# A change to a kernel

A Trainium2 kernel in Tile for eight cores. Each change is traced through the code before it is run; then its result is given, and at the end why.

## The inputs

From the reference program:

~~~python
kernel_name = 'mk_xattn_ffn_d1_seqx_r4_9a0e3e'
~~~

The reference program's inputs, by name, type and shape, before any split over the cores:

~~~text
x: bfloat16 [1, 2048, 256]
ctx_512: bfloat16 [1, 1601, 128]
L0_xattn_Wq: bfloat16 [256, 256]
L0_xattn_Wkv: bfloat16 [512, 128]
L0_xattn_Wo: bfloat16 [256, 256]
L0_ffn_kernel_router_DE: bfloat16 [256, 8]
L0_ffn_kernel_gating_EDF: bfloat16 [8, 256, 512]
L0_ffn_kernel_up_EDF: bfloat16 [8, 256, 512]
L0_ffn_kernel_down_EFD: bfloat16 [8, 512, 256]
~~~

## The kernel

This version passes the check below.

~~~python
import contextlib
import numpy as np
import concourse.bass as bass
from concourse import mybir
from concourse.masks import make_identity
from concourse.kernels.custom_comms.mesh import tile_mesh_allgather_device
F32 = mybir.dt.float32
BF = mybir.dt.bfloat16
ACT = mybir.ActivationFunctionType
ALU = mybir.AluOpType
T = 256
QB = 64
NB = T // QB
S = 1601
NJ = 12
E = 8
FF = 512
def input_shard_spec():
    return {"x": (None, ("core_a", "core_b", "hbm"), None)}
def _consts():
    c = np.zeros((128, 436), np.float32)
    p = np.arange(128)
    c[:, 0] = (p // 16) % 2 == 0
    c[:, 1] = (p // 16) % 2 == 1
    for h in range(8):
        c[:, 2 + h] = p // 16 == h
        c[:, 18 + 8 + h] = p // 16 == h
    for h in range(16):
        c[h, 34 + h % 2] = 1.0
        a = 164 + (h // 2) * 34 + (h % 2) * 17
        c[h, a:a + 17] = 1.0
    c[:, 36:164] = np.eye(128)
    return c
def kernel(tc, ins, outs):
    nc = tc.nc
    x_d = ins["x"][0]
    z_d = ins["ctx_512"][0]
    wq_d, wkv_d, wo_d = ins["L0_xattn_Wq"], ins["L0_xattn_Wkv"], ins["L0_xattn_Wo"]
    wr_d = ins["L0_ffn_kernel_router_DE"]
    wg_d, wu_d, wd_d = (ins["L0_ffn_kernel_gating_EDF"], ins["L0_ffn_kernel_up_EDF"],
                        ins["L0_ffn_kernel_down_EFD"])
    out_d = outs[0][0]
    const_d = nc.inline_tensor(_consts(), name="kconsts")
    with contextlib.ExitStack() as st:
        cp = st.enter_context(tc.sbuf_pool(name="cp", bufs=1))
        wk = st.enter_context(tc.sbuf_pool(name="wk", bufs=2))
        ptp = st.enter_context(tc.sbuf_pool(name="ptp", bufs=8))
        ps_s = st.enter_context(tc.psum_pool(name="ps_s", bufs=2))
        ps_o = st.enter_context(tc.psum_pool(name="ps_o", bufs=1))
        ps_g = st.enter_context(tc.psum_pool(name="ps_g", bufs=2))
        ps_m = st.enter_context(tc.psum_pool(name="ps_m", bufs=1))
        ET = mybir.EngineType
        st.enter_context(tc.manual_schedule(engines={ET.PE, ET.Activation, ET.DVE}))
        cst = cp.tile([128, 436], F32, name="cst")
        x_sb = cp.tile([128, 2, 256], BF, name="x_sb")
        z_sb = cp.tile([128, 13, 128], BF, name="z_sb")
        z64 = cp.tile([128, 128], BF, name="z64")
        wkv_sb = cp.tile([128, 4, 128], BF, name="wkv_sb")
        wq_sb = cp.tile([128, 2, 256], BF, name="wq_sb")
        wo_sb = cp.tile([128, 2, 256], BF, name="wo_sb")
        xr = x_d.rearrange("(t p) d -> p t d", p=128)
        wkvr = wkv_d.rearrange("(o p) l -> p o l", p=128)
        nc.sync.dma_start(out=x_sb[:, 0], in_=xr[:, 0])
        nc.scalar.dma_start(out=wkv_sb[:, 0], in_=wkvr[:, 0])
        nc.sync.dma_start(out=z_sb[:, 0:4, :], in_=z_d[0:512, :].rearrange("(p j) l -> p j l", p=128))
        nc.scalar.dma_start(out=wq_sb[:], in_=wq_d.rearrange("(o p) i -> p o i", p=128))
        nc.sync.dma_start(out=cst[:, 0:36], in_=const_d[:, 0:36])
        nc.sync.dma_start(out=z_sb[:, 4:12, :], in_=z_d[512:1536, :].rearrange("(p j) l -> p j l", p=128))
        nc.sync.dma_start(out=wkv_sb[:, 1:4], in_=wkvr[:, 1:4])
        nc.sync.dma_start(out=x_sb[:, 1], in_=xr[:, 1])
        nc.sync.dma_start(out=z64[0:64, :], in_=z_d[1536:1600, :])
        nc.sync.dma_start(out=z64[64:128, :], in_=z_d[1536:1600, :])
        nc.sync.dma_start(out=z_sb[0:1, 12, :], in_=z_d[1600:1601, :])
        nc.sync.dma_start(out=cst[:, 36:436], in_=const_d[:, 36:436])
        nc.sync.dma_start(out=wo_sb[:], in_=wo_d.rearrange("(o p) i -> p o i", p=128))
        x_res = cp.tile([64, NB, 256], BF, name="x_res")
        nc.sync.dma_start(out=x_res[:], in_=x_d.rearrange("(b p) d -> p b d", p=64))
        wr_b = cp.tile([128, 2, 8], BF, name="wr_b")
        nc.sync.dma_start(out=wr_b[:], in_=wr_d.rearrange("(k p) e -> p k e", p=128))
        wg = cp.tile([128, E, 2, FF], BF, name="wg")
        wu = cp.tile([128, E, 2, FF], BF, name="wu")
        wd = cp.tile([128, E, 4, 256], BF, name="wd")
        for e in range(E):
            nc.sync.dma_start(out=wg[:, e], in_=wg_d[e].rearrange("(k p) f -> p k f", p=128))
            nc.sync.dma_start(out=wu[:, e], in_=wu_d[e].rearrange("(k p) f -> p k f", p=128))
            nc.sync.dma_start(out=wd[:, e], in_=wd_d[e].rearrange("(f p) d -> p f d", p=128))
        zz = cp.tile([128, 512], BF, name="zz")
        nc.vector.memset(zz[:], 0.0)
        def warm(n, w=512):
            dum = ps_g.tile([128, 512], F32, name="dum", tag="g")
            for _ in range(n):
                nc.tensor.matmul(dum[:, 0:w], zz[:, 0:128], zz[:, 0:w])
        warm(5)
        tb = cp.tile([1, 1], F32, name="tb")
        nc.scalar.activation(tb[:], zz[0:1, 0:1], ACT.Exp)
        identb = cp.tile([128, 128], BF, name="identb")
        make_identity(nc, identb[:])
        ident = cst[:, 36:164]
        nhalf = cp.tile([128, 2], F32, name="nhalf")
        nc.gpsimd.memset(nhalf[:], -0.5)
        onesb = cp.tile([64, 128], BF, name="onesb")
        nc.gpsimd.memset(onesb[:], 1.0)
        V = cp.tile([128, NJ, 16, 17], BF, name="V")
        VL = cp.tile([128, 4, 2, 34], BF, name="VL")
        v1r = cp.tile([1, 16, 17], BF, name="v1r")
        def rstd_of(mv, n, w, out):
            ve = wk.tile([128, 2], F32, name="ve")
            nc.vector.tensor_scalar(ve[0:n, 0:w], mv, 1e-5, None, ALU.add)
            nc.gpsimd.tensor_tensor(out, ve[0:n, 0:w], nhalf[0:n, 0:w], ALU.pow)
        vcopy = nc.vector.tensor_copy
        acopy = nc.scalar.copy
        xn = cp.tile([128, 2, 256], BF, name="xn")
        ln = []
        for t in range(2):
            st1 = cp.tile([128, 6], F32, name=f"st1{t}")
            mv1 = cp.tile([128, 2], F32, name=f"mv1{t}")
            rs1 = cp.tile([128, 1], F32, name=f"rs1{t}")
            ln.append((st1, mv1, rs1))
        def ln_a(t):
            st1, mv1, rs1 = ln[t]
            nc.vector.bn_stats(st1[:], x_sb[:, t, :])
            nc.vector.bn_aggr(mv1[:], st1[:])
            rstd_of(mv1[:, 1:2], 128, 1, rs1[:])
        def ln_b(t):
            st1, mv1, rs1 = ln[t]
            nc.vector.tensor_scalar(xn[:, t, :], x_sb[:, t, :], mv1[:, 0:1], rs1[:], ALU.subtract, ALU.mult)
        wkvT = cp.tile([128, 512], BF, name="wkvT")
        wqT = cp.tile([128, 2, 256], BF, name="wqT")
        zT = cp.tile([128, 13 * 128], BF, name="zT")
        zT1 = cp.tile([128, 1], BF, name="zT1")
        KT = [cp.tile([128, 13 * 128], BF, name=f"KT{u}") for u in range(2)]
        K1 = [cp.tile([128, 1], F32, name=f"K1{u}") for u in range(2)]
        xnT = cp.tile([128, 2, 256], BF, name="xnT")
        Qp = [cp.tile([128, 2, T], BF, name=f"Qp{u}") for u in range(2)]
        Qz = [cp.tile([128, 4, 2, 128], BF, name=f"Qz{u}") for u in range(2)]
        for u in range(2):
            nc.gpsimd.memset(Qz[u][:], 0.0)
        def ztrans(c, eng):
            pz = ps_g.tile([128, 512], BF, name="pz", tag="g")
            for i in range(4):
                nc.tensor.transpose(pz[:, i * 128:(i + 1) * 128], z_sb[:, 4 * c + i, :], identb[:])
            eng(zT[:, c * 512:(c + 1) * 512], pz[:])
        def kproj(u, c, eng):
            pk = ps_g.tile([128, 512], F32, name="pk", tag="g")
            nc.tensor.matmul(pk[:], wkvT[:, u * 128:(u + 1) * 128], zT[:, c * 512:(c + 1) * 512])
            eng(KT[u][:, c * 512:(c + 1) * 512], pk[:])
        def vproj(j0, eng):
            pv = ps_g.tile([128, 2, 256], F32, name="pv", tag="g")
            for i in range(2):
                nc.tensor.matmul(pv[:, i, :], zT[:, (j0 + i) * 128:(j0 + i + 1) * 128], wkvT[:, 256:512])
            eng(V[:, j0:j0 + 2, :, 0:16], pv[:].rearrange("p i (h d) -> p i h d", d=16))
        def xtrans(t):
            px = ps_g.tile([128, 2, 128], BF, name="px", tag="g")
            for k in range(2):
                nc.tensor.transpose(px[:, k, :], xn[:, t, k * 128:(k + 1) * 128], identb[:])
            vcopy(xnT[:, :, t * 128:(t + 1) * 128], px[:])
        def qproj(u, t, split):
            ts = slice(t * 128, (t + 1) * 128)
            pqq = ps_g.tile([128, 128], F32, name="pqq", tag="g")
            for k in range(2):
                nc.tensor.matmul(pqq[:], wqT[:, k, u * 128:(u + 1) * 128], xnT[:, k, ts],
                                 start=(k == 0), stop=(k == 1))
            nc.vector.tensor_scalar(Qp[u][:, 0, ts], pqq[:], cst[:, 0:1], None, ALU.mult)
            if split:
                nc.scalar.mul(Qp[u][:, 1, ts], pqq[:], cst[:, 1:2])
            else:
                nc.vector.tensor_scalar(Qp[u][:, 1, ts], pqq[:], cst[:, 1:2], None, ALU.mult)
            if t == 0:
                for g in range(4):
                    rs = slice(32 * g, 32 * g + 32)
                    nc.gpsimd.tensor_copy(Qz[u][rs, g], Qp[u][rs, :, 0:128])
        ln_a(0)
        pw = ps_g.tile([128, 128], BF, name="pw", tag="g")
        nc.tensor.transpose(pw[:], wkv_sb[:, 0, :], identb[:])
        acopy(wkvT[:, 0:128], pw[:])
        warm(1)
        pz = ps_g.tile([128, 512], BF, name="pz0", tag="g")
        for i in range(4):
            nc.tensor.transpose(pz[:, i * 128:(i + 1) * 128], z_sb[:, i, :], identb[:])
        acopy(zT[:, 0:256], pz[:, 0:256])
        ln_b(0)
        vcopy(zT[:, 256:512], pz[:, 256:512])
        pq = ps_g.tile([128, 2, 256], BF, name="pq", tag="g")
        for k in range(2):
            for o in range(2):
                nc.tensor.transpose(pq[:, k, o * 128:(o + 1) * 128], wq_sb[:, o, k * 128:(k + 1) * 128], identb[:])
        vcopy(wqT[:], pq[:])
        xtrans(0)
        pk = ps_g.tile([128, 512], F32, name="pk0", tag="g")
        for i in range(2):
            nc.tensor.matmul(pk[:, 256 * i:256 * i + 256], wkvT[:, 0:128], zT[:, 256 * i:256 * i + 256])
        acopy(KT[0][:, 0:512], pk[:])
        qproj(0, 0, False)
        nc.gpsimd.memset(V[:, :, :, 16:17], 1.0)
        nc.gpsimd.memset(VL[:], 0.0)
        nc.gpsimd.memset(VL[0:64, :, 0, :].rearrange("p g (a c) -> p g a c", a=2)[:, :, :, 16:17], 1.0)
        nc.gpsimd.memset(VL[64:128, :, 1, :].rearrange("p g (a c) -> p g a c", a=2)[:, :, :, 16:17], 1.0)
        nc.gpsimd.memset(v1r[:], 1.0)
        wr = cp.tile([128, 2, 8], F32, name="wr")
        nc.gpsimd.tensor_copy(wr[:], wr_b[:])
        woT = cp.tile([128, 2, 256], BF, name="woT")
        wops = []
        for o in range(2):
            for par in range(2):
                wop = cp.tile([128, 8, 16], BF, name=f"wop{o}{par}")
                nc.gpsimd.tensor_copy(wop[:], wo_sb[:, o, :].rearrange("p (r a d) -> p r a d", a=2, d=16)[:, :, par, :])
                wops.append(wop)
        V1 = cp.tile([16, 272], BF, name="V1")
        P1 = cp.tile([16, NB, 2, QB], BF, name="P1")
        kbs = [cp.tile([128, 16], BF, name=f"kb{u}") for u in range(2)]
        def wkv_rest():
            pw = ps_g.tile([128, 384], BF, name="pwr", tag="g")
            for o in range(3):
                nc.tensor.transpose(pw[:, o * 128:(o + 1) * 128], wkv_sb[:, o + 1, :], identb[:])
            vcopy(wkvT[:, 128:512], pw[:])
        def left_t():
            pz = ps_g.tile([128, 256], BF, name="pz3", tag="g")
            nc.tensor.transpose(pz[:, 0:128], z64[:], identb[:])
            nc.tensor.transpose(pz[:, 128:129], z_sb[0:1, 12, :], identb[0:1, 0:1])
            vcopy(zT[:, 1536:1664], pz[:, 0:128])
            vcopy(zT1[:], pz[:, 128:129])
        def left_k():
            for u in range(2):
                pk = ps_g.tile([128, 65], F32, name="pk3", tag="g")
                nc.tensor.matmul(pk[:, 0:64], wkvT[:, u * 128:(u + 1) * 128], zT[:, 1536:1600])
                nc.tensor.matmul(pk[:, 64:65], wkvT[:, u * 128:(u + 1) * 128], zT1[:])
                vcopy(KT[u][:, 1536:1600], pk[:, 0:64])
                vcopy(K1[u][:], pk[:, 64:65])
                nc.vector.tensor_scalar(kbs[u][:], cst[:, 2 + 16 * u:18 + 16 * u], K1[u][:], None, ALU.mult)
        def left_v():
            pv = ps_g.tile([128, 256], F32, name="pv3", tag="g")
            nc.tensor.matmul(pv[:], zT[:, 1536:1664], wkvT[:, 256:512])
            for u in range(2):
                sl = slice(64 * u, 64 * u + 64)
                for a in range(2):
                    vcopy(VL[sl, :, u, 17 * a:17 * a + 16],
                          pv[sl, 128 * u:128 * u + 128].rearrange("p (g a d) -> p g a d", a=2, d=16)[:, :, a, :])
        def left_v1():
            pv1 = ps_g.tile([1, 256], F32, name="pv1", tag="g")
            nc.tensor.matmul(pv1[:], zT1[:], wkvT[:, 256:512])
            vcopy(v1r[:, :, 0:16], pv1[:].rearrange("p (h d) -> p h d", d=16))
        def left_v1b():
            pv1b = ps_g.tile([16, 272], F32, name="pv1b", tag="g")
            nc.tensor.matmul(pv1b[:], onesb[0:1, 0:16], v1r[:].rearrange("p h d -> p (h d)"))
            nc.vector.tensor_tensor(V1[:], pv1b[:], cst[0:16, 164:436], ALU.mult)
        def wo_t(o):
            pw2 = ps_g.tile([128, 2, 128], BF, name="pw2", tag="g")
            for par in range(2):
                nc.tensor.transpose(pw2[:, par, :], wops[2 * o + par][:].rearrange("p r d -> p (r d)"), identb[:])
            vcopy(woT[:, :, o * 128:(o + 1) * 128], pw2[:])
        p1 = cp.tile([16, T], F32, name="p1")
        def key1_s():
            ps1 = ps_g.tile([16, 256], F32, name="ps1", tag="g")
            n = 0
            for u in range(2):
                for par in range(2):
                    nc.tensor.matmul(ps1[:], kbs[u][:], Qp[u][:, par, :], start=(n == 0), stop=(n == 3))
                    n += 1
            nc.scalar.activation(p1[:], ps1[:], ACT.Exp, scale=0.25)
            for par in range(2):
                nc.vector.tensor_scalar(P1[:, :, par, :], p1[:].rearrange("p (b q) -> p b q", b=NB),
                                        cst[0:16, 34 + par:35 + par], None, ALU.mult)
        def prologue_rest():
            for f in (lambda: ztrans(1, vcopy), wkv_rest, lambda: kproj(0, 1, vcopy), lambda: ztrans(2, vcopy),
                      lambda: kproj(0, 2, vcopy), lambda: vproj(0, vcopy), lambda: vproj(2, vcopy),
                      lambda: qproj(1, 0, False), lambda: kproj(1, 0, vcopy), lambda: vproj(4, vcopy),
                      lambda: vproj(6, vcopy), lambda: kproj(1, 1, vcopy), lambda: vproj(8, vcopy),
                      lambda: vproj(10, vcopy), left_t, lambda: kproj(1, 2, vcopy), lambda: ln_a(1),
                      left_k, lambda: ln_b(1), left_v, left_v1, lambda: xtrans(1), left_v1b,
                      lambda: qproj(0, 1, False), lambda: qproj(1, 1, False), lambda: wo_t(0), lambda: wo_t(1),
                      key1_s):
                f()
                yield
        def chain(b, o_ps, ctx):
            r = wk.tile([128, 8], F32, name="r")
            on = wk.tile([128, 8, 16], F32, name="on")
            for a in range(2):
                sl = slice(64 * a, 64 * a + 64)
                nc.vector.reciprocal(r[sl, :], o_ps[sl, :, 17 * a + 16])
                nc.vector.tensor_tensor(on[sl, :, :], o_ps[sl, :, 17 * a:17 * a + 16],
                                        r[sl, :].unsqueeze(2).to_broadcast([64, 8, 16]), ALU.mult)
            for _ in range(2):
                yield
            pt = ps_m.tile([128, 128], F32, name="pt", tag="m")
            nc.tensor.transpose(pt[:], on[:].rearrange("p r d -> p (r d)"), ident)
            oT = wk.tile([128, 2, 128], BF, name="oT")
            vcopy(oT[:, 0, :], pt[:])
            nc.vector.tensor_tensor(oT[:, 1, :], pt[:], oT[:, 0, :], ALU.subtract)
            for _ in range(2):
                yield
            pw3 = ps_m.tile([64, 256], F32, name="pw3", tag="m")
            n = 0
            for hl in range(2):
                for a in range(2):
                    nc.tensor.matmul(pw3[:], oT[:, hl, 64 * a:64 * a + 64], woT[:, a, :], start=(n == 0), stop=(n == 3))
                    n += 1
            x1 = wk.tile([64, 256], F32, name="x1")
            nc.vector.tensor_tensor(x1[:], pw3[:], x_res[:, b, :], ALU.add)
            st2 = wk.tile([64, 6], F32, name="st2")
            mv2 = wk.tile([64, 2], F32, name="mv2")
            rs2 = wk.tile([64, 1], F32, name="rs2")
            nc.vector.bn_stats(st2[:], x1[:])
            nc.vector.bn_aggr(mv2[:], st2[:])
            rstd_of(mv2[:, 1:2], 64, 1, rs2[:])
            xn2 = wk.tile([64, 256], F32, name="xn2")
            nc.vector.tensor_scalar(xn2[:], x1[:], mv2[:, 0:1], rs2[:], ALU.subtract, ALU.mult)
            for _ in range(4):
                yield
            px2 = ps_m.tile([128, 2, 64], F32, name="px2", tag="m")
            for k in range(2):
                nc.tensor.transpose(px2[:, k, :], xn2[:, k * 128:(k + 1) * 128], cst[0:64, 36:100])
            xT = wk.tile([128, 2, 64], F32, name="xT")
            xTb = wk.tile([128, 2, 64], BF, name="xTb")
            vcopy(xT[:], px2[:])
            vcopy(xTb[:], px2[:])
            for _ in range(2):
                yield
            pr = ps_m.tile([64, 8], F32, name="pr", tag="m")
            for k in range(2):
                nc.tensor.matmul(pr[:], xT[:, k, :], wr[:, k, :], start=(k == 0), stop=(k == 1))
            lg = wk.tile([64, 8], F32, name="lg")
            vcopy(lg[:], pr[:])
            m8 = wk.tile([64, 8], F32, name="m8")
            nc.vector.max(m8[:], lg[:])
            nm = wk.tile([64, 1], F32, name="nm")
            nc.vector.tensor_scalar(nm[:], m8[:, 0:1], -1.0, None, ALU.mult)
            for _ in range(2):
                yield
            pe = wk.tile([64, 8], F32, name="pe")
            sm = wk.tile([64, 1], F32, name="sm")
            nc.scalar.activation(pe[:], lg[:], ACT.Exp, bias=nm[:], accum_out=sm[:])
            rr = wk.tile([64, 1], F32, name="rr")
            nc.vector.reciprocal(rr[:], sm[:])
            for _ in range(2):
                yield
            ep = wk.tile([64, 8], F32, name="ep")
            nc.scalar.activation(ep[:], pe[:], ACT.Exp, scale=rr[:])
            me = wk.tile([64, 8], F32, name="me")
            s2 = wk.tile([64, 1], F32, name="s2")
            nc.vector.scalar_tensor_tensor(me[:], lg[:], m8[:, 1:2], ep[:], ALU.is_ge, ALU.mult, accum_out=s2[:])
            r2 = wk.tile([64, 1], F32, name="r2")
            nc.vector.reciprocal(r2[:], s2[:])
            w = wk.tile([64, 8], BF, name="w")
            nc.vector.tensor_scalar(w[:], me[:], r2[:], 0.5, ALU.mult, ALU.mult)
            wdg = wk.tile([64, 8, 64], BF, name="wdg")
            nc.vector.tensor_tensor(wdg[:], identb[0:64, 0:64].unsqueeze(1).to_broadcast([64, 8, 64]),
                                    w[:].unsqueeze(2).to_broadcast([64, 8, 64]), ALU.mult)
            for _ in range(4):
                yield
            pwb = ps_m.tile([128, 8, 64], F32, name="pwb", tag="m")
            nc.tensor.matmul(pwb[:].rearrange("p e t -> p (e t)"), onesb[:], wdg[:].rearrange("p e t -> p (e t)"))
            xw = wk.tile([128, 2, 8, 64], BF, name="xw")
            for k in range(2):
                nc.vector.tensor_tensor(xw[:, k], pwb[:], xTb[:, k, :].unsqueeze(1).to_broadcast([128, 8, 64]), ALU.mult)
            ctx.update(x1=x1, xTb=xTb, xw=xw)
            for _ in range(2):
                yield
        every = cp.tile([64, NB, 8, 256], BF, name="every")
        def experts(b, ctx):
            x1, xTb, xw = ctx["x1"], ctx["xTb"], ctx["xw"]
            fresh = b + 2 not in d_tiles
            if fresh:
                pd = ps_o.tile([128, 400], F32, name="od", tag="o")[:, 272:400].rearrange("p (r c) -> p r c", c=64)
            else:
                pd = d_tiles[b + 2]
            tail = b >= NB - 2
            if tail:
                done = []
            hs = {}
            pgs = {}
            def gate(e):
                pgs[e] = ps_g.tile([128, 2, 4, 64], F32, name="pg", tag="g")
                for f in range(4):
                    for k in range(2):
                        nc.tensor.matmul(pgs[e][:, 0, f, :], wg[:, e, k, f * 128:(f + 1) * 128], xTb[:, k, :],
                                         start=(k == 0), stop=(k == 1))
            def up(e):
                for f in range(4):
                    for k in range(2):
                        nc.tensor.matmul(pgs[e][:, 1, f, :], wu[:, e, k, f * 128:(f + 1) * 128], xw[:, k, e, :],
                                         start=(k == 0), stop=(k == 1))
            def tanh(e):
                th = wk.tile([128, 4, 64], F32, name="th", bufs=3)
                nc.scalar.activation(th[:], pgs[e][:, 0], ACT.Tanh, scale=0.5)
                return th
            def prod(e, th):
                pg = pgs.pop(e)
                a = wk.tile([128, 4, 64], F32, name="a")
                nc.vector.scalar_tensor_tensor(a[:], th[:], 1.0, pg[:, 0], ALU.add, ALU.mult)
                h = wk.tile([128, 4, 64], BF, name="h", bufs=4)
                nc.vector.tensor_tensor(h[:], a[:], pg[:, 1], ALU.mult)
                hs[e] = h
            def down(e):
                h = hs.pop(e)
                for dd in range(2):
                    for f in range(4):
                        nc.tensor.matmul(pd[:, dd, :], wd[:, e, f, dd * 128:(dd + 1) * 128], h[:, f, :],
                                         start=(fresh and e == 0 and f == 0 and dd == 0), stop=(e == E - 1 and f == 3),
                                         skip_group_check=True)
            th = None
            for e in range(E):
                gate(e)
                yield
                if th is not None:
                    prod(e - 1, th)
                up(e)
                th = tanh(e)
                yield
                if e >= 2:
                    down(e - 2)
                yield
            prod(E - 1, th)
            down(E - 2)
            yield
            down(E - 1)
            ds = wk.tile([128, 2, 64], F32, name="ds")
            vcopy(ds[:], pd)
            yield
            yield
            pf = ps_m.tile([64, 256], F32, name="pf", tag="m")
            for dd in range(2):
                nc.tensor.transpose(pf[:, dd * 128:(dd + 1) * 128], ds[:, dd, :], ident)
            Y = wk.tile([64, 256], BF, name="Y")
            nc.vector.tensor_tensor(Y[:], pf[:], x1[:], ALU.add)
            tile_mesh_allgather_device(tc, every[:, b], Y[:], "R p f -> S p R f",
                                       replica_groups=[list(range(8))])
            nc.sync.dma_start(out=out_d.rearrange("(r b p) d -> b p r d", r=8, p=64)[b], in_=every[:, b])
            yield
        slots = [(b, s) for b in range(NB) for s in range(25)]
        banks = [(k, g) for k in range(25) for g in range(4)]
        tiles = [banks[i:i + 2] for i in range(0, 100, 2)]
        o_tiles = {}
        d_tiles = {}
        left = {b: 100 for b in range(NB)}
        started = set()
        def scores(tl, full=False):
            ps = ps_s.tile([128, 2, 4, 2, 64], F32, name="ps", tag="s")
            for i in range(4):
                for bi, (k, g) in enumerate(tl):
                    b, s = slots[4 * k + i]
                    rows = slice(32 * g, 32 * g + 32)
                    if full and s < 24:
                        u, j = divmod(s, 12)
                        nc.tensor.matmul(ps[:, bi, i], KT[u][:, j * 128:(j + 1) * 128],
                                         Qz[u][:, g, :, b * QB:(b + 1) * QB])
                    elif full:
                        for u in range(2):
                            nc.tensor.matmul(ps[64 * u:64 * u + 64, bi, i], KT[u][:, 1536:1600],
                                             Qz[u][:, g, :, b * QB:(b + 1) * QB], tile_position=(0, 64 * u))
                    elif s < 24:
                        u, j = divmod(s, 12)
                        nc.tensor.matmul(ps[:, bi, i], KT[u][rows, j * 128:(j + 1) * 128],
                                         Qp[u][rows, :, b * QB:(b + 1) * QB], tile_position=(32 * g, 0))
                    else:
                        for u in range(2):
                            nc.tensor.matmul(ps[64 * u:64 * u + 64, bi, i], KT[u][rows, 1536:1600],
                                             Qp[u][rows, :, b * QB:(b + 1) * QB], tile_position=(32 * g, 64 * u))
            pt = ptp.tile([128, 2, 4, 128], BF, name="ptile")
            nc.scalar.activation(pt[:].rearrange("p a b c -> p (a b c)"), ps[:].rearrange("p a b c d -> p (a b c d)"),
                                 ACT.Exp, scale=0.25)
            return pt
        pend = []
        cur_b = [0]
        def av(b, s, g, pslot):
            if b not in o_tiles:
                od = ps_o.tile([128, 400], F32, name="od", tag="o")
                o_tiles[b] = od[:, 0:272].rearrange("p (r c) -> p r c", c=34)
                d_tiles[b] = od[:, 272:400].rearrange("p (r c) -> p r c", c=64)
            o = o_tiles[b]
            first = b not in started
            started.add(b)
            if s < 24:
                u, j = divmod(s, 12)
                pr = 4 * u + g
                nc.tensor.matmul(o[:, pr, :], pslot,
                                 V[:, j, 2 * pr:2 * pr + 2, :].rearrange("p a c -> p (a c)"),
                                 start=first, stop=False, skip_group_check=True)
            else:
                nc.tensor.matmul(o.rearrange("p (u g) c -> p u g c", u=2)[:, :, g, :], pslot,
                                 VL[:, g, :, :], start=False, stop=False, skip_group_check=True)
            left[b] -= 1
            if left[b] == 0:
                nc.tensor.matmul(o.rearrange("p r c -> p (r c)"),
                                 P1[:, b].rearrange("p a q -> p (a q)"),
                                 V1[:], start=False, stop=True, skip_group_check=True)
        def av_push(tl, pt):
            for bi, (k, g) in enumerate(tl):
                for i in range(4):
                    b, s = slots[4 * k + i]
                    pend.append((b, s, g, pt[:, bi, i, :]))
        def av_run():
            b = cur_b[0]
            rest = []
            for it in pend:
                if it[0] == b:
                    av(*it)
                else:
                    rest.append(it)
            pend[:] = rest
            if left[b] == 0:
                block_done(b)
                cur_b[0] = min(b + 1, NB - 1)
        chains = [prologue_rest()]
        ffns = []
        active = []
        ctxs = []
        def step(q):
            while q:
                try:
                    next(q[0])
                    return
                except StopIteration:
                    q.pop(0)
        def block_done(b):
            ctx = {}
            def go():
                yield from chain(b, o_tiles[b], ctx)
                ffns.append(experts(b, ctx))
            c = go()
            next(c)
            chains.append(c)
        n_t = len(tiles)
        hist = []
        credit = 0.0
        na = 0
        nfr = 0
        for ti in range(n_t + 2):
            if ti < n_t:
                full = 14 <= ti < 24 and not active
                hist.append((tiles[ti], scores(tiles[ti], full)))
            step(chains)
            credit += 2.2
            lag = 5 if ti < 12 else max(2, 5 - (ti - 10) // 2)
            for half in range(2):
                while active and credit >= (1.0 if half else 2.0):
                    step(active)
                    credit -= 1.0
                if not active:
                    credit = 0.0
                if half:
                    break
                while na <= ti - lag:
                    av_push(*hist[na])
                    na += 1
                if cur_b[0] == 3 and 3 not in d_tiles:
                    while active:
                        step(active)
                av_run()
                if ti == n_t + 1:
                    av_run()
                if ffns and not active and nfr + 2 in d_tiles:
                    nfr += 1
                    active.append(ffns.pop(0))
                step(chains)
        active += ffns
        ffns.clear()
        while chains or active or ffns:
            step(chains)
            active += ffns
            ffns.clear()
            step(active)
            step(active)
~~~

## The check

Each version is built for the chip and then run in the instruction-level simulator with its race detector on. The run must end, and the outputs must be finite and agree with the reference within bounds. A version can fail by a data race, a semaphore race, a deadlock, NaN or inf, wrong values, a read of memory that it has not written, or a refusal by the build. The simulator fills memory that was never written with NaN and refuses most reads of bytes that still belong to an earlier tile. Tile gives a tile its slot at its first write; tiles of one tag take their slots in the order in which the code first writes them, while other ready work may be reordered; a deadlock over slots is found when the kernel is built.

## Change 1, to the kernel above

~~~diff
--- before.py
+++ after.py
@@ -44,7 +44,7 @@
     with contextlib.ExitStack() as st:
         cp = st.enter_context(tc.sbuf_pool(name="cp", bufs=1))
         wk = st.enter_context(tc.sbuf_pool(name="wk", bufs=2))
-        ptp = st.enter_context(tc.sbuf_pool(name="ptp", bufs=8))
+        ptp = st.enter_context(tc.sbuf_pool(name="ptp", bufs=12))
         ps_s = st.enter_context(tc.psum_pool(name="ps_s", bufs=2))
         ps_o = st.enter_context(tc.psum_pool(name="ps_o", bufs=1))
         ps_g = st.enter_context(tc.psum_pool(name="ps_g", bufs=2))
@@ -132,7 +132,7 @@
         K1 = [cp.tile([128, 1], F32, name=f"K1{u}") for u in range(2)]
         xnT = cp.tile([128, 2, 256], BF, name="xnT")
         Qp = [cp.tile([128, 2, T], BF, name=f"Qp{u}") for u in range(2)]
-        Qz = [cp.tile([128, 4, 2, 128], BF, name=f"Qz{u}") for u in range(2)]
+        Qz = [cp.tile([128, 4, 2, T], BF, name=f"Qz{u}") for u in range(2)]
         for u in range(2):
             nc.gpsimd.memset(Qz[u][:], 0.0)
         def ztrans(c, eng):
@@ -165,10 +165,9 @@
                 nc.scalar.mul(Qp[u][:, 1, ts], pqq[:], cst[:, 1:2])
             else:
                 nc.vector.tensor_scalar(Qp[u][:, 1, ts], pqq[:], cst[:, 1:2], None, ALU.mult)
-            if t == 0:
-                for g in range(4):
-                    rs = slice(32 * g, 32 * g + 32)
-                    nc.gpsimd.tensor_copy(Qz[u][rs, g], Qp[u][rs, :, 0:128])
+            for g in range(4):
+                rs = slice(32 * g, 32 * g + 32)
+                nc.gpsimd.tensor_copy(Qz[u][rs, g, :, ts], Qp[u][rs, :, ts])
         ln_a(0)
         pw = ps_g.tile([128, 128], BF, name="pw", tag="g")
         nc.tensor.transpose(pw[:], wkv_sb[:, 0, :], identb[:])
@@ -279,22 +278,20 @@
                 nc.vector.reciprocal(r[sl, :], o_ps[sl, :, 17 * a + 16])
                 nc.vector.tensor_tensor(on[sl, :, :], o_ps[sl, :, 17 * a:17 * a + 16],
                                         r[sl, :].unsqueeze(2).to_broadcast([64, 8, 16]), ALU.mult)
-            for _ in range(2):
-                yield
+            yield
             pt = ps_m.tile([128, 128], F32, name="pt", tag="m")
             nc.tensor.transpose(pt[:], on[:].rearrange("p r d -> p (r d)"), ident)
             oT = wk.tile([128, 2, 128], BF, name="oT")
             vcopy(oT[:, 0, :], pt[:])
             nc.vector.tensor_tensor(oT[:, 1, :], pt[:], oT[:, 0, :], ALU.subtract)
-            for _ in range(2):
-                yield
+            yield
             pw3 = ps_m.tile([64, 256], F32, name="pw3", tag="m")
             n = 0
             for hl in range(2):
                 for a in range(2):
                     nc.tensor.matmul(pw3[:], oT[:, hl, 64 * a:64 * a + 64], woT[:, a, :], start=(n == 0), stop=(n == 3))
                     n += 1
-            x1 = wk.tile([64, 256], F32, name="x1")
+            x1 = wk.tile([64, 256], F32, name="x1", bufs=4)
             nc.vector.tensor_tensor(x1[:], pw3[:], x_res[:, b, :], ALU.add)
             st2 = wk.tile([64, 6], F32, name="st2")
             mv2 = wk.tile([64, 2], F32, name="mv2")
@@ -302,19 +299,18 @@
             nc.vector.bn_stats(st2[:], x1[:])
             nc.vector.bn_aggr(mv2[:], st2[:])
             rstd_of(mv2[:, 1:2], 64, 1, rs2[:])
+            yield
             xn2 = wk.tile([64, 256], F32, name="xn2")
             nc.vector.tensor_scalar(xn2[:], x1[:], mv2[:, 0:1], rs2[:], ALU.subtract, ALU.mult)
-            for _ in range(4):
-                yield
+            yield
             px2 = ps_m.tile([128, 2, 64], F32, name="px2", tag="m")
             for k in range(2):
                 nc.tensor.transpose(px2[:, k, :], xn2[:, k * 128:(k + 1) * 128], cst[0:64, 36:100])
             xT = wk.tile([128, 2, 64], F32, name="xT")
-            xTb = wk.tile([128, 2, 64], BF, name="xTb")
+            xTb = wk.tile([128, 2, 64], BF, name="xTb", bufs=4)
             vcopy(xT[:], px2[:])
             vcopy(xTb[:], px2[:])
-            for _ in range(2):
-                yield
+            yield
             pr = ps_m.tile([64, 8], F32, name="pr", tag="m")
             for k in range(2):
                 nc.tensor.matmul(pr[:], xT[:, k, :], wr[:, k, :], start=(k == 0), stop=(k == 1))
@@ -324,17 +320,17 @@
             nc.vector.max(m8[:], lg[:])
             nm = wk.tile([64, 1], F32, name="nm")
             nc.vector.tensor_scalar(nm[:], m8[:, 0:1], -1.0, None, ALU.mult)
-            for _ in range(2):
-                yield
+            yield
             pe = wk.tile([64, 8], F32, name="pe")
             sm = wk.tile([64, 1], F32, name="sm")
             nc.scalar.activation(pe[:], lg[:], ACT.Exp, bias=nm[:], accum_out=sm[:])
+            yield
             rr = wk.tile([64, 1], F32, name="rr")
             nc.vector.reciprocal(rr[:], sm[:])
-            for _ in range(2):
-                yield
+            yield
             ep = wk.tile([64, 8], F32, name="ep")
             nc.scalar.activation(ep[:], pe[:], ACT.Exp, scale=rr[:])
+            yield
             me = wk.tile([64, 8], F32, name="me")
             s2 = wk.tile([64, 1], F32, name="s2")
             nc.vector.scalar_tensor_tensor(me[:], lg[:], m8[:, 1:2], ep[:], ALU.is_ge, ALU.mult, accum_out=s2[:])
@@ -345,87 +341,85 @@
             wdg = wk.tile([64, 8, 64], BF, name="wdg")
             nc.vector.tensor_tensor(wdg[:], identb[0:64, 0:64].unsqueeze(1).to_broadcast([64, 8, 64]),
                                     w[:].unsqueeze(2).to_broadcast([64, 8, 64]), ALU.mult)
-            for _ in range(4):
-                yield
+            yield
             pwb = ps_m.tile([128, 8, 64], F32, name="pwb", tag="m")
             nc.tensor.matmul(pwb[:].rearrange("p e t -> p (e t)"), onesb[:], wdg[:].rearrange("p e t -> p (e t)"))
-            xw = wk.tile([128, 2, 8, 64], BF, name="xw")
+            xw = wk.tile([128, 2, 8, 64], BF, name="xw", bufs=4)
             for k in range(2):
                 nc.vector.tensor_tensor(xw[:, k], pwb[:], xTb[:, k, :].unsqueeze(1).to_broadcast([128, 8, 64]), ALU.mult)
             ctx.update(x1=x1, xTb=xTb, xw=xw)
-            for _ in range(2):
-                yield
+            yield
         every = cp.tile([64, NB, 8, 256], BF, name="every")
-        def experts(b, ctx):
-            x1, xTb, xw = ctx["x1"], ctx["xTb"], ctx["xw"]
-            fresh = b + 2 not in d_tiles
-            if fresh:
-                pd = ps_o.tile([128, 400], F32, name="od", tag="o")[:, 272:400].rearrange("p (r c) -> p r c", c=64)
-            else:
-                pd = d_tiles[b + 2]
-            tail = b >= NB - 2
-            if tail:
-                done = []
-            hs = {}
-            pgs = {}
-            def gate(e):
-                pgs[e] = ps_g.tile([128, 2, 4, 64], F32, name="pg", tag="g")
+        class Experts:
+            def __init__(self, b, ctx):
+                self.b, self.x1, self.xTb, self.xw = b, ctx["x1"], ctx["xTb"], ctx["xw"]
+                self.pd = None
+                self.next = 0
+                self.q_tanh, self.q_prod, self.q_down = [], [], []
+            def gate_up(self, half, pool=None):
+                if half == 0:
+                    if pool is None:
+                        self.pg = ps_g.tile([128, 2, 4, 64], F32, name="pg", tag="g")
+                    else:
+                        self.pg = pool.tile([128, 2, 4, 2, 64], F32, name="pg", tag="s")[:, 0].rearrange(
+                            "p (a f) c q -> p a (f c) q", a=2)
+                e, pg = self.next, self.pg
                 for f in range(4):
                     for k in range(2):
-                        nc.tensor.matmul(pgs[e][:, 0, f, :], wg[:, e, k, f * 128:(f + 1) * 128], xTb[:, k, :],
-                                         start=(k == 0), stop=(k == 1))
-            def up(e):
-                for f in range(4):
-                    for k in range(2):
-                        nc.tensor.matmul(pgs[e][:, 1, f, :], wu[:, e, k, f * 128:(f + 1) * 128], xw[:, k, e, :],
-                                         start=(k == 0), stop=(k == 1))
-            def tanh(e):
+                        if half == 0:
+                            nc.tensor.matmul(pg[:, 0, f, :], wg[:, e, k, f * 128:(f + 1) * 128], self.xTb[:, k, :],
+                                             start=(k == 0), stop=(k == 1))
+                        else:
+                            nc.tensor.matmul(pg[:, 1, f, :], wu[:, e, k, f * 128:(f + 1) * 128], self.xw[:, k, e, :],
+                                             start=(k == 0), stop=(k == 1))
+                if half == 1:
+                    self.next += 1
+                    self.q_tanh.append((e, pg))
+            def tanh(self, it):
+                e, pg = it
                 th = wk.tile([128, 4, 64], F32, name="th", bufs=3)
-                nc.scalar.activation(th[:], pgs[e][:, 0], ACT.Tanh, scale=0.5)
-                return th
-            def prod(e, th):
-                pg = pgs.pop(e)
+                nc.scalar.activation(th[:], pg[:, 0], ACT.Tanh, scale=0.5)
+                self.q_prod.append((e, pg, th))
+            def prod(self, it):
+                e, pg, th = it
                 a = wk.tile([128, 4, 64], F32, name="a")
                 nc.vector.scalar_tensor_tensor(a[:], th[:], 1.0, pg[:, 0], ALU.add, ALU.mult)
                 h = wk.tile([128, 4, 64], BF, name="h", bufs=4)
                 nc.vector.tensor_tensor(h[:], a[:], pg[:, 1], ALU.mult)
-                hs[e] = h
-            def down(e):
-                h = hs.pop(e)
+                self.q_down.append((e, h))
+            def down(self, it):
+                e, h = it
+                if self.pd is None:
+                    self.fresh = self.b + 2 not in d_tiles
+                    if self.fresh:
+                        od = ps_o.tile([128, 400], F32, name="od", tag="o")
+                        self.pd = od[:, 272:400].rearrange("p (r c) -> p r c", c=64)
+                    else:
+                        self.pd = d_tiles[self.b + 2]
                 for dd in range(2):
                     for f in range(4):
-                        nc.tensor.matmul(pd[:, dd, :], wd[:, e, f, dd * 128:(dd + 1) * 128], h[:, f, :],
-                                         start=(fresh and e == 0 and f == 0 and dd == 0), stop=(e == E - 1 and f == 3),
-                                         skip_group_check=True)
-            th = None
-            for e in range(E):
-                gate(e)
+                        nc.tensor.matmul(self.pd[:, dd, :], wd[:, e, f, dd * 128:(dd + 1) * 128], h[:, f, :],
+                                         start=(self.fresh and e == 0 and f == 0 and dd == 0),
+                                         stop=(e == E - 1 and f == 3), skip_group_check=True)
+                if e == E - 1:
+                    fins.append(self.finish())
+                    next(fins[-1])
+            def idle(self):
+                return self.next == E and not (self.q_tanh or self.q_prod or self.q_down)
+            def finish(self):
+                b = self.b
+                ds = wk.tile([128, 2, 64], F32, name="ds")
+                vcopy(ds[:], self.pd)
                 yield
-                if th is not None:
-                    prod(e - 1, th)
-                up(e)
-                th = tanh(e)
+                pf = ps_m.tile([64, 256], F32, name="pf", tag="m")
+                for dd in range(2):
+                    nc.tensor.transpose(pf[:, dd * 128:(dd + 1) * 128], ds[:, dd, :], ident)
+                Y = wk.tile([64, 256], BF, name="Y")
+                nc.vector.tensor_tensor(Y[:], pf[:], self.x1[:], ALU.add)
+                tile_mesh_allgather_device(tc, every[:, b], Y[:], "R p f -> S p R f",
+                                           replica_groups=[list(range(8))])
+                nc.sync.dma_start(out=out_d.rearrange("(r b p) d -> b p r d", r=8, p=64)[b], in_=every[:, b])
                 yield
-                if e >= 2:
-                    down(e - 2)
-                yield
-            prod(E - 1, th)
-            down(E - 2)
-            yield
-            down(E - 1)
-            ds = wk.tile([128, 2, 64], F32, name="ds")
-            vcopy(ds[:], pd)
-            yield
-            yield
-            pf = ps_m.tile([64, 256], F32, name="pf", tag="m")
-            for dd in range(2):
-                nc.tensor.transpose(pf[:, dd * 128:(dd + 1) * 128], ds[:, dd, :], ident)
-            Y = wk.tile([64, 256], BF, name="Y")
-            nc.vector.tensor_tensor(Y[:], pf[:], x1[:], ALU.add)
-            tile_mesh_allgather_device(tc, every[:, b], Y[:], "R p f -> S p R f",
-                                       replica_groups=[list(range(8))])
-            nc.sync.dma_start(out=out_d.rearrange("(r b p) d -> b p r d", r=8, p=64)[b], in_=every[:, b])
-            yield
         slots = [(b, s) for b in range(NB) for s in range(25)]
         banks = [(k, g) for k in range(25) for g in range(4)]
         tiles = [banks[i:i + 2] for i in range(0, 100, 2)]
@@ -455,6 +449,8 @@
                         for u in range(2):
                             nc.tensor.matmul(ps[64 * u:64 * u + 64, bi, i], KT[u][rows, 1536:1600],
                                              Qp[u][rows, :, b * QB:(b + 1) * QB], tile_position=(32 * g, 64 * u))
+            return ps
+        def expo(ps):
             pt = ptp.tile([128, 2, 4, 128], BF, name="ptile")
             nc.scalar.activation(pt[:].rearrange("p a b c -> p (a b c)"), ps[:].rearrange("p a b c d -> p (a b c d)"),
                                  ACT.Exp, scale=0.25)
@@ -500,10 +496,8 @@
             if left[b] == 0:
                 block_done(b)
                 cur_b[0] = min(b + 1, NB - 1)
-        chains = [prologue_rest()]
-        ffns = []
-        active = []
-        ctxs = []
+        jobs = prologue_rest()
+        chains, ffns, fins = [], [], []
         def step(q):
             while q:
                 try:
@@ -515,48 +509,77 @@
             ctx = {}
             def go():
                 yield from chain(b, o_tiles[b], ctx)
-                ffns.append(experts(b, ctx))
+                ffns.append(Experts(b, ctx))
             c = go()
             next(c)
             chains.append(c)
+        def chain_step():
+            if chains:
+                try:
+                    next(chains[0])
+                except StopIteration:
+                    chains.pop(0)
         n_t = len(tiles)
-        hist = []
+        pts = []
         credit = 0.0
         na = 0
-        nfr = 0
         for ti in range(n_t + 2):
+            x = ffns[0] if ffns and ffns[0].b + 2 in d_tiles else None
+            busy = x is not None and x.next < E
             if ti < n_t:
-                full = 14 <= ti < 24 and not active
-                hist.append((tiles[ti], scores(tiles[ti], full)))
-            step(chains)
-            credit += 2.2
+                ps = scores(tiles[ti], full=(ti >= 2 and not busy))
+            next(jobs, None)
+            n_prod = n_down = 0
+            if x is not None:
+                n_prod, n_down = len(x.q_prod), len(x.q_down)
+                while x.q_tanh:
+                    x.tanh(x.q_tanh.pop(0))
+            if ti < n_t:
+                pts.append((tiles[ti], expo(ps)))
+            chain_step()
+            step(fins)
+            new = False
+            if x is not None:
+                for _ in range(n_prod):
+                    x.prod(x.q_prod.pop(0))
+                for _ in range(n_down):
+                    x.down(x.q_down.pop(0))
+                credit += 0.9
+                if x.next < E and credit >= 1.0:
+                    new = True
+                    credit -= 1.0
+                    x.gate_up(0)
             lag = 5 if ti < 12 else max(2, 5 - (ti - 10) // 2)
-            for half in range(2):
-                while active and credit >= (1.0 if half else 2.0):
-                    step(active)
-                    credit -= 1.0
-                if not active:
-                    credit = 0.0
-                if half:
-                    break
-                while na <= ti - lag:
-                    av_push(*hist[na])
-                    na += 1
-                if cur_b[0] == 3 and 3 not in d_tiles:
-                    while active:
-                        step(active)
+            while na <= ti - lag:
+                av_push(*pts[na])
+                na += 1
+            cb = cur_b[0]
+            if cb < 3 or cb in d_tiles or not any(f.b == cb - 3 for f in ffns):
                 av_run()
-                if ti == n_t + 1:
-                    av_run()
-                if ffns and not active and nfr + 2 in d_tiles:
-                    nfr += 1
-                    active.append(ffns.pop(0))
-                step(chains)
-        active += ffns
-        ffns.clear()
-        while chains or active or ffns:
-            step(chains)
-            active += ffns
-            ffns.clear()
-            step(active)
-            step(active)
+            if ti == n_t + 1:
+                av_run()
+            next(jobs, None)
+            if new:
+                x.gate_up(1)
+            if x is not None and x.idle():
+                ffns.pop(0)
+                credit = 0.0
+        while chains or ffns or fins:
+            x = ffns[0] if ffns else None
+            chain_step()
+            step(fins)
+            if x is not None:
+                n_prod, n_down = len(x.q_prod), len(x.q_down)
+                while x.q_tanh:
+                    x.tanh(x.q_tanh.pop(0))
+                for _ in range(n_prod):
+                    x.prod(x.q_prod.pop(0))
+                if x.next < E:
+                    pool = ps_s if x.next % 2 else None
+                    x.gate_up(0, pool)
+                    chain_step()
+                    x.gate_up(1, pool)
+                for _ in range(n_down):
+                    x.down(x.q_down.pop(0))
+                if x.idle():
+                    ffns.pop(0)
~~~

### Trace

Step 1. The hunks in order.
- `ptp` goes from 8 to 12 slots.
- `Qz` grows from 128 to `T`=256 columns per (g, parity).
- `qproj` copies into `Qz` for both values of t.
- `chain` yields less often; `x1`, `xTb` and `xw` get `bufs=4`.
- The generator `experts` becomes class `Experts`, with queues `q_tanh`, `q_prod`, `q_down` and a generator `finish`. In the tail, `gate_up` may take its PSUM tile from `ps_s`, tag "s".
- `expo` is split from `scores`.
- `prologue_rest` runs as `jobs`, apart from `chains`; the main and tail loops are rewritten.

Step 2. Space. `ptile` is 2 KiB, so `ptp` adds 8 KiB. The two `Qz` tiles add 4 KiB, `xw` 4 KiB, `x1` 2 KiB, `xTb` 0.5 KiB. The large tiles are `wg`, `wu`, `wd` at 16 KiB each and `every` at 16 KiB; the rest are small, far below the roughly 208 KiB usable. PSUM stays at 4+1+2+1 = 8 banks. Space closes.

Step 3. Jobs against consumers. Iteration ti runs jobs 2ti and 2ti+1. `kproj(0,1)` is job 2 (ti=1); KT[0] chunk 1 is first read at k=1, ti=2. `kproj(0,2)` is job 4 (ti=2), read at ti=4. `qproj(1,0)` is job 7 (ti=3) and `kproj(1,0)` job 8 (ti=4); u=1 starts at s=12, k=3, ti=6. `kproj(1,1)` is job 11 (ti=5), read at ti=8; `kproj(1,2)` is job 15 (ti=7), read at ti=10; `left_k` is job 17 (ti=8), read at ti=12. `key1_s`, job 27, runs at ti=13, and `P1` is read when block 0 ends. With lag 3 at ti=15, tile 12 is pushed; at ti=16 tile 13 is, so block 0 ends at ti=16. `V` is written at ti=2 to 6 and read from ti=5 on, each chunk earlier than its use. `woT` is complete at ti=13, before the chain needs it. Every producer is written first.

Step 4. Does `full=(ti >= 2 and not busy)` read unwritten `Qz`? The memset zeroes all of it, then `tensor_copy(Qz[u][rs, g, :, ts], Qp[u][rs, :, ts])` fills [32,2,128] from the same shape. Both are SBUF, so GpSimd may touch them. Block 2 starts at slot 50, k=12, ti=24; `qproj(0,1)` and `qproj(1,1)` are jobs 23 and 24, at ti=11 and 12. Tile orders memset, copy and matmul through the tile. Rows outside group g are zero, so the 128-row contraction equals the 32-row one.

Step 5. The branch `elif full` with s=24 had not run before: the old range 14..23 covers slots 28..47, which hold no s=24. It now runs at ti=12, 13, 24 and 25. Operands: `KT[u][:, 1536:1600]` is [128,64], `Qz` gives [128,2,64], output is `ps[64 * u:64 * u + 64, bi, i]` with `tile_position=(0, 64 * u)`. The Trainium skill's TensorE page takes the row position from the SBUF start partition and the column position from the output start partition; these are 0 and 64u. KT columns 1536:1600 are written in `left_k`. Both u writes use the full row group and disjoint output quadrants, so no two row tiles meet in a bank. Legal.

Step 6. Chain timing. `chain` has 11 yields. Block 0 ends at ti=16 and consumes the first; `chain_step` at ti=17..27 finishes it, and Experts 0 is appended at ti=27. Block 1 ends at ti=27; its chain runs 28..38. Block 2 ends at ti=39; its chain runs 40..50.

Step 7. The single `ps_o` slot. Experts 0 needs `2 in d_tiles`, set by `av` at ti=28, so x is Experts 0 from ti=29. Credit is 0.9, then 1.8: experts are gated at ti=30..37 (the last with 1.1). e=7 has tanh at 38, prod at 39, down at 40, which calls `next(fins[-1])` and so emits `vcopy(ds[:], self.pd)`. Could block 3's first `av` come earlier on PE and wait for ever on od[2]? At ti=40 Experts 0 is still in `ffns`, so the test `not any(f.b == cb - 3 for f in ffns)` holds `av_run` back; at ti=41 it passes, after the copy. No cycle. Experts 1 runs from ti=42, gates at 43..50, and uses od[3], whose opening matmul with `start=first` was emitted at ti=41, before any down. Its bits for columns 272..399 are therefore clear at the first down, which overwrites.

Step 8. `ptile` slots. While block 3 waits, tiles 36 to 41 are alive at ti=41: six of twelve. At ti=17, 12 to 17 are alive, also six. Scores of ti need the exp of ti-2, emitted earlier on ACT.

Step 9. Expert slots. `n_prod` and `n_down` are taken before tanh, so e goes gate at t, tanh t+1, prod t+2, down t+3. `x.prod` precedes `x.gate_up(0)`, so two `pg` are alive, equal to `ps_g`'s two. The jobs, which also use tag "g", ended at ti=13. `th` has at most two alive of three, `h` two of four. `ps_m` tiles are written and read within one step each.

Step 10. The end. At ti=51 the first `av_run` finishes block 3; the second finds `pend` empty and `left[3] == 0`, so `block_done(3)` runs twice. The old loop also pushed tile 49 at ti=51 and called `av_run` twice, so five allgathers occur in both. Does the repeat break the new slots? Both copies read od[3] at once, before any fresh "o" tile; `on` and `r` have two slots. The fifth `x1`, `xTb`, `xw` take the slots of block 0, whose last readers were emitted by ti=41. The second result equals the first. How the allgather orders a repeated write of `every[:, 3]` is inside an unseen helper.

Step 11. Tail. Experts 1 still has e=7 to multiply and two downs; it is popped before Experts 2 is gated. Experts 2's first down opens a fresh od, needing od[3]'s release: its readers and Experts 1's copy were all emitted. The flag is start only for e=0, f=0, dd=0; the PSUM page says this clears the bank's bits, so dd=1 overwrites. Each later fresh od waits only for the preceding `finish` copy.

Step 12. The "s" view: `[:,0]` gives [128,4,2,64]; the split a=2, f=2 and merge (f c) has steps 128 and 64, contiguous, giving [128,2,4,64] in one bank. Its slots were released by exps already emitted. Class methods reach `fins`, `d_tiles`, `every` as closures, all bound before the first call. The loop ends when `chains`, `ffns` and `fins` drain.

Step 13. Weighing. No fault was found. The riskiest new access is block 3's first `av` into the single `ps_o` slot, closed by the test on `f.b == cb - 3`; second is the first use of the full s=24 branch, closed by matching tile positions. The forecast is a pass, with some doubt left for the unseen allgather and the combined rearrange.

Verdict before the run: it passes the check (chance of passing: 86 in 100).

### Result

The version passed the check.

## Why change 1 passed

A near version deadlocked:

~~~text
concourse.bass_interp.DeadlockException: Deadlock detected!
Tile od_1541 (needed by I-1542, InstMatmult from kernel.py::471) is waiting for a slot of tag 'o' of pool 'ps_o' (bufs=1); all of that tag's slots are held by od_1020.
If the tiles on a line above must be live at the same time, raise bufs= for their tag or give some of them another tag.
Core 0, ins I-1543, InstMatmult from kernel.py::471 deadlocked waiting for instruction I-1542, InstMatmult from kernel.py::471 to start in instruction I-1543
Core 0, ins I-1544, InstMatmult from kernel.py::471 deadlocked waiting for instruction I-1543, InstMatmult from kernel.py::471 to start in instruction I-1544
[cut]
~~~

From that version to this one (the hunks that bear on the fault; 4 others are left out):

~~~diff
--- before.py
+++ after.py
@@ -545,5 +545,5 @@
                 for _ in range(n_down):
                     x.down(x.q_down.pop(0))
-                credit += 0.72
+                credit += 0.9
                 if x.next < E and credit >= 1.0:
                     new = True
@@ -554,5 +554,7 @@
                 av_push(*pts[na])
                 na += 1
-            av_run()
+            cb = cur_b[0]
+            if cb < 3 or cb in d_tiles or not any(f.b == cb - 3 for f in ffns):
+                av_run()
             if ti == n_t + 1:
                 av_run()
~~~

The place most easily broken is the single slot of tag `"o"` in `ps_o`. Block 2's `od` also holds the output of `Experts` 0, since `self.pd = d_tiles[self.b + 2]`, so it is free only after the last down and `vcopy(ds[:], self.pd)`. PE, Activation and DVE are named in `manual_schedule`, read here as keeping them in code order. An earlier matmul of block 3 on PE would therefore block those downs.

Here the gates fall at ti=30..37. The down of e=7 and the copy are emitted at ti=40, ahead of that trip's `av_run`. The guard on `f.b == cb - 3` also skips `av_run` at ti=40, so block 3 first writes its tile at ti=41.

The near version added 0.72 and called `av_run()` unconditionally. By the printed loop its gates fall at 30, 31, 33, 34, 35, 37, 38 and 40, so the downs of e=6 and e=7 come at 41 and 43, after block 3's first `av` at ti=40. The message fits: `od_1541` waits while `od_1020` holds the slot. The message does not name the blocks. Counted in the version that passed, whose printed hunks keep the same line numbers, line 471 is the matmul of `av` for s < 24, so the waiter opens a block's tile. Only block 3 opens its tile after one that an expert also writes, so these are block 3's and block 2's tiles. The rule, that the instructions of the waiter's in-order engine that one slot's release needs must be ahead of the waiter, comes from the code and the message. In the original kernel `while active: step(active)` drained the experts first. Either changed line alone: not run, though 0.9 by itself already puts the copy first.

On a chip. No chip run of this version is shown, and a pass in the simulator leaves that open.

The trace in hindsight. The forecast was right. Step 7 decided it: it asked whether block 3's first `av` could wait for ever on od[2], and closed it with the guard. Its schedule recounts: gates at 30..37, last down at 40, `av` at 41. It did not add that at 0.9 the downs precede `av_run` within ti=40 even without the guard. Step 10 left the repeated write of `every[:, 3]` to an unseen helper, and step 13 kept doubt about the allgather and the combined rearrange; the pass settles both for the simulator only.

To carry over. When one PSUM slot is shared by an accumulator and a later consumer on an in-order engine, count by loop trip when the last user is emitted and when the next tile is first written, and find the line that keeps that order if the pacing changes.
